# Moving the high/low split of the second output weight onto one engine, and reordering the first weight and token loads

A Trainium2 kernel in raw Bass, reviewed for correctness before it was run.

## The reference

~~~python
import numpy as np
import jax
import jax.numpy as jnp
def _softmax(x, axis=-1):
    return jax.nn.softmax(x, axis=axis)
def _gelu(x):
    return jax.nn.gelu(x, approximate=True)
def _silu(x):
    return jax.nn.silu(x)
def _sigmoid(x):
    return jax.nn.sigmoid(x)
def _layernorm(x, axis=-1, eps=1e-05):
    m = jnp.mean(x, axis=axis, keepdims=True)
    v = jnp.var(x, axis=axis, keepdims=True)
    return (x - m) / jnp.sqrt(v + eps)
def _scatter_add(tgt, idx, src, axis=0):
    return tgt.at[idx].add(src)
def _segment_sum(src, seg, n):
    return jax.ops.segment_sum(src, seg, n)
kernel_name = 'mk_xattn_seq_d2_seqx_r4_8c29da'
def setup_inputs(seed: int=0):
    np.random.seed(seed)
    _w = jnp.asarray
    def _rec_inputs():
        import jax
        import jax.numpy as jnp
        _rk = jax.random.key(seed)
        x = -0.0001177 + 0.9999 * jax.random.normal(jax.random.fold_in(_rk, 1), (2, 512, 320), jnp.float32)
        _lenS = 512 - jax.random.randint(jax.random.fold_in(_rk, 7), (2,), 0, max(1, 512 // 4) + 1, jnp.int32)
        _lenS2 = 1024 - jax.random.randint(jax.random.fold_in(_rk, 8), (2,), 0, max(1, 1024 // 4) + 1, jnp.int32)
        _ctx_768P = jax.random.normal(jax.random.fold_in(_rk, 11), (2, 16, 192), jnp.float32)
        _ctx_768c = jax.random.dirichlet(jax.random.fold_in(_rk, 511), 0.3 * jnp.ones((16,), jnp.float32), (2, 1024))
        _ctx_768t = jnp.einsum('bsk,bkd->bsd', _ctx_768c, _ctx_768P)
        _ctx_768t = _ctx_768t * jax.lax.rsqrt(jnp.mean(jnp.square(_ctx_768t)) + 1e-12) * 0.953939
        ctx_768 = 0.00217967 + 0.999525 * (_ctx_768t + 0.3 * jax.random.normal(jax.random.fold_in(_rk, 611), (2, 1024, 192), jnp.float32))
        return (x, ctx_768)
    x, ctx_768 = _rec_inputs()
    def _L0_xattn_setup():
        import jax, jax.numpy as jnp
        import numpy as np
        B, S, DM, DC = (16, 1024, 320, 192)
        N_AOE, N_IMG, N_DELTA = (16, 16, 16)
        ANAT_GATE, DIS_GATE, DELTA_SCALE = (0.5, 0.5, 1.0)
        def _heads(x, h):
            b, s, d = x.shape
            return x.reshape(b, s, h, d // h).transpose(0, 2, 1, 3)
        def _attend(q, k, v, scale):
            scores = jnp.einsum('bhqd,bhkd->bhqk', q, k) * scale
            probs = jax.nn.softmax(scores, axis=-1)
            return jnp.einsum('bhqk,bhkd->bhqd', probs, v)
        key = jax.random.key(seed)
        ks = jax.random.split(key, 9)
        def lin(k, fan_in, fan_out):
            return jax.random.normal(k, (fan_in, fan_out), jnp.float32) / np.sqrt(fan_in)
        return {'hidden_states': jax.random.normal(ks[0], (B, S, DM), jnp.float32), 'encoder_hidden_states': jax.random.normal(ks[1], (B, N_AOE + N_IMG + N_DELTA, DC), jnp.float32), 'w_q': lin(ks[2], DM, DM), 'w_k': lin(ks[3], DC, DM), 'w_v': lin(ks[4], DC, DM), 'w_k_dis': lin(ks[5], DC, DM), 'w_v_dis': lin(ks[6], DC, DM), 'w_out': lin(ks[7], DM, DM), 'b_out': jnp.zeros((DM,), jnp.float32), 'n_heads': 8}
    _L0_xattn_all = _L0_xattn_setup()
    _L0_xattn_in = {k: v for k, v in _L0_xattn_all.items() if k in ('w_q', 'w_k', 'w_v', 'w_k_dis', 'w_v_dis', 'w_out', 'b_out')}
    del _L0_xattn_all
    def _L1_xattn_setup():
        import jax, jax.numpy as jnp
        import numpy as np
        HEADS = 20
        NUM_AOE = 16
        NUM_IP = 16
        key = jax.random.key(seed)
        ks = jax.random.split(key, 7)
        B, Sq, H = (8, 1024, 320)
        Skv, C = (109, 192)
        scale = 0.02
        return {'hidden_states': jax.random.normal(ks[0], (B, Sq, H), jnp.float32), 'encoder_hidden_states': jax.random.normal(ks[1], (B, Skv, C), jnp.float32), 'Wq': jax.random.normal(ks[2], (H, H), jnp.float32) * scale, 'Wk': jax.random.normal(ks[3], (C, H), jnp.float32) * scale, 'Wv': jax.random.normal(ks[4], (C, H), jnp.float32) * scale, 'Wo': jax.random.normal(ks[5], (H, H), jnp.float32) * scale, 'bo': jnp.zeros((H,), jnp.float32)}
    _L1_xattn_all = _L1_xattn_setup()
    _L1_xattn_in = {k: v for k, v in _L1_xattn_all.items() if k in ('Wq', 'Wk', 'Wv', 'Wo', 'bo')}
    del _L1_xattn_all
    return {'x': x, 'ctx_768': ctx_768, 'L0_xattn_w_q': _L0_xattn_in['w_q'], 'L0_xattn_w_k': _L0_xattn_in['w_k'], 'L0_xattn_w_v': _L0_xattn_in['w_v'], 'L0_xattn_w_k_dis': _L0_xattn_in['w_k_dis'], 'L0_xattn_w_v_dis': _L0_xattn_in['w_v_dis'], 'L0_xattn_w_out': _L0_xattn_in['w_out'], 'L0_xattn_b_out': _L0_xattn_in['b_out'], 'L1_xattn_Wq': _L1_xattn_in['Wq'], 'L1_xattn_Wk': _L1_xattn_in['Wk'], 'L1_xattn_Wv': _L1_xattn_in['Wv'], 'L1_xattn_Wo': _L1_xattn_in['Wo'], 'L1_xattn_bo': _L1_xattn_in['bo']}
def reference(x, ctx_768, L0_xattn_w_q, L0_xattn_w_k, L0_xattn_w_v, L0_xattn_w_k_dis, L0_xattn_w_v_dis, L0_xattn_w_out, L0_xattn_b_out, L1_xattn_Wq, L1_xattn_Wk, L1_xattn_Wv, L1_xattn_Wo, L1_xattn_bo):
    import jax
    import jax.numpy as jnp
    def _L0_xattn_ref(hidden_states, encoder_hidden_states, w_q, w_k, w_v, w_k_dis, w_v_dis, w_out, b_out, n_heads):
        import jax, jax.numpy as jnp
        import numpy as np
        B, S, DM, DC = (16, 1024, 320, 192)
        N_AOE, N_IMG, N_DELTA = (16, 16, 16)
        ANAT_GATE, DIS_GATE, DELTA_SCALE = (0.5, 0.5, 1.0)
        def _heads(x, h):
            b, s, d = x.shape
            return x.reshape(b, s, h, d // h).transpose(0, 2, 1, 3)
        def _attend(q, k, v, scale):
            scores = jnp.einsum('bhqd,bhkd->bhqk', q, k) * scale
            probs = jax.nn.softmax(scores, axis=-1)
            return jnp.einsum('bhqk,bhkd->bhqd', probs, v)
        residual = hidden_states
        dh = DM // n_heads
        scale = 1.0 / np.sqrt(dh)
        dis_tok = encoder_hidden_states[:, :N_AOE, :]
        anat_tok = encoder_hidden_states[:, N_AOE:N_AOE + N_IMG, :]
        delta_tok = encoder_hidden_states[:, -N_DELTA:, :]
        q = _heads(hidden_states @ w_q, n_heads)
        z_anat = _attend(q, _heads(anat_tok @ w_k, n_heads), _heads(anat_tok @ w_v, n_heads), scale)
        z_dis = _attend(q, _heads(dis_tok @ w_k_dis, n_heads), _heads(dis_tok @ w_v_dis, n_heads), scale)
        z_delta = _attend(q, _heads(delta_tok @ w_k_dis, n_heads), _heads(delta_tok @ w_v_dis, n_heads), scale)
        z = ANAT_GATE * z_anat + DIS_GATE * z_dis + DELTA_SCALE * z_delta
        out = z.transpose(0, 2, 1, 3).reshape(hidden_states.shape[0], -1, DM)
        out = out @ w_out + b_out
        return out + residual
    def _L1_xattn_ref(hidden_states, encoder_hidden_states, Wq, Wk, Wv, Wo, bo):
        import jax, jax.numpy as jnp
        import numpy as np
        HEADS = 20
        NUM_AOE = 16
        NUM_IP = 16
        B, Sq, H = hidden_states.shape
        Skv = encoder_hidden_states.shape[1]
        head_dim = H // HEADS
        residual = hidden_states
        q = (hidden_states @ Wq).reshape(B, Sq, HEADS, head_dim).transpose(0, 2, 1, 3)
        k = (encoder_hidden_states @ Wk).reshape(B, Skv, HEADS, head_dim).transpose(0, 2, 1, 3)
        v = (encoder_hidden_states @ Wv).reshape(B, Skv, HEADS, head_dim).transpose(0, 2, 1, 3)
        scores = jnp.einsum('bhqd,bhkd->bhqk', q, k) / jnp.sqrt(jnp.asarray(head_dim, q.dtype))
        probs = jax.nn.softmax(scores, axis=-1)
        scale_aoe = jnp.asarray(1.0, probs.dtype)
        scale_ip = jnp.asarray(1.0, probs.dtype)
        idx = jnp.arange(Skv)
        scale_vector = jnp.where(idx < NUM_AOE, scale_aoe, 1.0)
        scale_vector = jnp.where(idx >= Skv - NUM_IP, scale_vector * scale_ip, scale_vector)
        probs = probs * scale_vector
        probs = probs / probs.sum(axis=-1, keepdims=True)
        out = jnp.einsum('bhqk,bhkd->bhqd', probs, v)
        out = out.transpose(0, 2, 1, 3).reshape(B, Sq, H)
        out = out @ Wo + bo
        return out + residual
    x = _L0_xattn_ref(x, ctx_768, L0_xattn_w_q, L0_xattn_w_k, L0_xattn_w_v, L0_xattn_w_k_dis, L0_xattn_w_v_dis, L0_xattn_w_out, L0_xattn_b_out, 8)
    x = _L1_xattn_ref(x, ctx_768, L1_xattn_Wq, L1_xattn_Wk, L1_xattn_Wv, L1_xattn_Wo, L1_xattn_bo)
    return x
_drawn_inputs = setup_inputs
def setup_inputs(seed=0):
    import zlib
    import numpy as np
    out = dict(_drawn_inputs(seed))
    spreads = {'L0_xattn_b_out': (0.0, 0.1), 'L1_xattn_bo': (0.0, 0.1)}
    factors = {'L1_xattn_Wq': 8.0, 'L1_xattn_Wk': 8.0}
    for name, (base, spread) in spreads.items():
        noise = np.random.default_rng([zlib.crc32(name.encode()), seed]).standard_normal(out[name].shape)
        drawn = base * np.exp(spread * noise) if base else spread * noise
        out[name] = jnp.asarray(drawn.astype(out[name].dtype))
    for name, factor in factors.items():
        out[name] = (out[name] * factor).astype(out[name].dtype)
    return out
~~~

## The kernel before

This version passed the check below.

Parts that the change does not touch are left out, as marked.

~~~python
import concourse.bass as bass
import itertools
import numpy as np
from concourse import mybir
from contextlib import ExitStack
ALU = mybir.AluOpType
ACT = mybir.ActivationFunctionType
AX = mybir.AxisListType
F32 = mybir.dt.float32
BF16 = mybir.dt.bfloat16
F32R = mybir.dt.float32r
def two_layer_cross_attention(nc, x, ctx_768, w_q0, w_k0, w_v0, w_kd0, w_vd0, w_out0, b_out0,
                              w_q1, w_k1, w_v1, w_o1, b_o1, out):
    B, SQ, DM = x.shape
    SK, DC = ctx_768.shape[1:]
    P = 128
    NT = B * SQ // P
    TB = NT // B
    NKT = SK // P
    H0, D0, NS, TOK = 8, 40, 3, 16
    SETS = (0, SK - TOK, TOK)
    KEY0 = NS * TOK
    COL0 = H0 * KEY0
    H1, D1, GH = 20, 16, 4
    GW = GH * D1
    GB = H1 // GH
    NG = B * GB
    CH = [(0, 128), (128, 128), (256, 64)]
    CC = [(0, 128), (128, 64)]
    HC = [(0, 3), (3, 3), (6, 2)]
    NPAIR = [(0, 0), (0, 1), (1, 0)]
    STK = len(NPAIR) * D1
    HALF = P // 2
    PAIRS = GH // 2
    SIDES = [(0, slice(0, STK)), (HALF, slice(HALF, HALF + STK))]
    PB = 4
    BUF = 4
    UNITS = GH * TB * 2
    NM = NG * UNITS
    STEPS = NG * NKT
    LOAD = 16 * 2 * 2 * len(NPAIR)
    EARLY = [("warm", 0, 8), ("xT", 0, 0), ("xT", 0, 1), ("tok",), ("xT", 0, 2), ("w", 0), ("warm", 1, 8), ("kvp", 0), ("kvp", 1), ("cT", 0),
# ... lines 43 to 59 left out
    POOL_FROM = 8
    LEAD = sum(u[0] == "m" for u in EARLY)
    X_AT = {4: ("neg", 1), 8: ("turn", 0), 11: ("neg", 2), 16: ("turn", 1), 21: ("neg", 3), 25: ("turn", 2), 29: ("neg", 4), 32: ("turn", 3),
# ... lines 63 to 65 left out
    M_COUNT = [5, 2, 3, 3, 5, 5, 4, 3,  5, 3, 4, 5, 3, 3, 3, 5,  5, 3, 3, 3, 5, 5, 3, 4,
               4, 4, 3, 3, 3, 4, 5, 4,  5, 4, 3, 4, 5, 3, 3, 3,  4, 5, 3, 3, 3, 5, 4, 4,
               5, 4, 3, 4, 4, 4, 4, 4,  4, 4, 4, 5, 4, 4, 5, 3,  5, 3, 3, 4, 3, 0, 0, 0,  0, 0, 0, 0, 0, 0, 0, 0]
    SPLIT = {5, 6, 15, 20, 30, 31, 36}
    M_FROM = [LEAD + sum(M_COUNT[:t]) for t in range(STEPS + 1)]
    WO1_AT = 48
    TAIL = [("res", 7), ("turnH", 0), ("turnH", 1), ("finA", 4), ("finA", 5), ("ftB", 0), ("ftB", 1), ("finA", 6), ("finA", 7),
            ("finB", 4), ("finB", 5), ("finB", 6), ("finB", 7)]
    LAST_M = max(t for t in range(STEPS) if M_COUNT[t])
    NEG_STEP = [max([t for t in range(STEPS) if M_FROM[t] < (g + 1) * UNITS], default=-1) for g in range(NG)]
    X_STEPS = {u: sorted(t for t in X_AT if X_AT[t] == u) for u in X_AT.values()}
    HELD = {t for at in X_STEPS.values() for t in range(at[0], at[-1] + 1)}
# ... lines 78 to 83 left out
    def place_all():
# ... lines 85 to 93 left out
        for t in range(STEPS):
            ms, m = list(range(M_FROM[t], M_FROM[t + 1])), GH * (t + 1)
            for h in range(max(GH, len(ms))):
                if h == 3 and t in X_AT and t == X_STEPS[X_AT[t]][0]:
                    placed(X_AT[t], 7)
                if h < len(ms):
                    placed(("m", ms[h]), next(m_ring))
                if h < GH and m < GH * STEPS:
# ... lines 102 to 109 left out
    place_all()
    order = [u for u in bank_of if u[0] in "kqv"]
    proj_no = {u: f for f, u in enumerate(order)}
    split_no = {u: k for k, u in enumerate(u for u in order if u[0] != "v")}
    k_parts = nc.dram_tensor("k_parts", [2, B * DM, SK], F32, kind="Internal").ap()
    q_parts = nc.dram_tensor("q_parts", [2, B * DM, SQ], F32, kind="Internal").ap()
    with ExitStack() as ctx:
        def sb(name, shape, dt=F32):
            return ctx.enter_context(nc.sbuf_tensor(name, shape, dt))
        def passing(*tensors):
            with ExitStack() as place:
                return [place.enter_context(nc.sbuf_tensor(name, shape, F32)) for name, shape in tensors]
        def sem(name):
            return ctx.enter_context(nc.semaphore(name))
        ident_f = sb("ident_f", [P, P])
        xs = sb("xs", [P, NT, DM])
        cs0, wq0, _, wk1, wv1, wout0 = passing(("cs0", [P, NKT, DC]), ("wq0", [P, 3, DM]), ("V_first_end", [P, 64]),
                                               ("wk1", [P, 2, DM]), ("wv1", [P, 2, DM]), ("wout0", [P, 3, DM]))
        V = sb("V", [P, NG, NKT, GW])
# ... lines 129 to 133 left out
        KS = [KSa[:, j, :, :] for j in range(3)]
        q0T0, x0T0 = passing(("q0T0", [P, 3, SQ]), ("x0T0", [P, 3, SQ]))
        QSa = sb("QS", [P, 3, PAIRS, SQ], F32R)
        QS = [QSa[:, j, :, :] for j in range(3)]
# ... lines 138 to 142 left out
        VS = sb("VS", [P, 2, NKT, GH, 2 * D1])
# ... lines 144 to 180 left out
        ps = ctx.enter_context(nc.psum_tensor("ps", [P, 8, 512], F32))
# ... lines 182 to 184 left out
        c_in = [sem(f"c_in{b}") for b in range(B)]
        tok_in, wq0_in, wk0_in, wv0_in, wout0_in = sem("tok_in"), sem("wq0_in"), sem("wk0_in"), sem("wv0_in"), sem("wout0_in")
        wq1_in, wk1_in, wv1_in, wo1_in, bias_in = sem("wq1_in"), sem("wk1_in"), sem("wv1_in"), sem("wo1_in"), sem("bias_in")
        id_step, id_ready, mask_step, mask_ready = sem("id_step"), sem("id_ready"), sem("mask_step"), sem("mask_ready")
        zero_ready, ones_ready, vs_ready = sem("zero_ready"), sem("ones_ready"), sem("vs_ready")
# ... lines 190 to 199 left out
        x1T_mm, x1T_copied, x1T_low, x1b_done = sem("x1T_mm"), sem("x1T_copied"), sem("x1T_low"), sem("x1b_done")
        w_high = sem("w_high")
        w_low = [sem(f"w_low{m}") for m in range(5)]
        proj_mm, v_copied = sem("proj_mm"), sem("v_copied")
        hi_done, lo_done, raw_done, pool_lo_done = sem("hi_done"), sem("lo_done"), sem("raw_done"), sem("pool_lo_done")
        stored = [sem(f"stored{k}") for k in range(len(split_no))]
        stack_in = [sem(f"stack_in{j}") for j in range(BUF)]
        v_staged, max_mm, max_done = sem("v_staged"), sem("max_mm"), sem("max_done")
# ... lines 208 to 219 left out
        block = ctx.enter_context(nc.Block())
        split_weights = [(wq0, wq0h, wq0l, 2, wq0_in), (wk1, wk1h, wk1l, 1, wk1_in), (wq1, wq1h, wq1l, 2, wq1_in),
                         (wv1, wv1h, wv1l, 1, wv1_in), (wo1, wo1h, wo1l, 2, wo1_in)]
        WQ0, WK1, WQ1, WV1, WO1 = range(5)
        SPLIT_BY_DVE = (WQ0, WK1, WQ1, WV1)
        def products(w_cols, wh, wl, x_cols, xh, xl):
            whole = wh.shape[1] - 1
            pairs = []
            for k in range(whole):
                pairs += [(wh[:, k, w_cols], xh[:, k, x_cols]), (wh[:, k, w_cols], xl[:, k, x_cols]), (wl[:, k, w_cols], xh[:, k, x_cols])]
            pairs += [(wh[:, whole, w_cols], xh[:, whole, x_cols]), (wl[:, whole, w_cols], xh[:, whole, x_cols])]
            return [(a.bitcast(F32R), b.bitcast(F32R)) for a, b in pairs]
        def outputs_over_sums(g, o):
            dst = attn[:, :, g, :].rearrange("p q (h d) -> p q h d", d=D1)
            o = o.rearrange("p (m c) -> p m c", c=2 * D1)[:, :, 0:D1].rearrange("p (q h) d -> p q h d", q=TB)
            return dst, o, o_rec[:, :].rearrange("p (q h) -> p q h", q=TB).unsqueeze(3).to_broadcast([P, TB, GH, D1])
        def load_weight(eng, dst, w, rows, s):
            whole, rest = w.shape[0] // rows, w.shape[0] % rows
            eng.dma_start(dst[0:rows, 0:whole, :], w[0:whole * rows, :].rearrange("(c p) n -> p c n", p=rows)).then_inc(s, 16)
            eng.dma_start(dst[0:rest, whole, :], w[whole * rows:, :]).then_inc(s, 16)
        def local(t):
            return slice(t % TB * P, (t % TB + 1) * P)
# ... lines 242 to 244 left out
        def _(sp):
            xv = x.rearrange("b (p t) n -> b p t n", p=P)
            cv = ctx_768.rearrange("b (p t) n -> b p t n", p=P)
            sp.dma_start(xs[:, 0:TB, :], xv[0]).then_inc(x_in[0], 16)
            load_weight(sp, wkd0, w_kd0, P, wk0_in)
            load_weight(sp, wk0, w_k0, P, wk0_in)
            load_weight(sp, wvd0, w_vd0, P, wv0_in)
            load_weight(sp, wv0, w_v0, P, wv0_in)
            sp.dma_start(cs0[:, :, :], cv[0]).then_inc(c_in[0], 16)
            load_weight(sp, wout0, w_out0, HC[0][1] * D0, wout0_in)
            sp.dma_start(xs[:, TB:NT, :], xv[1]).then_inc(x_in[1], 16)
            for dst, b in ((bias0, b_out0), (bias1, b_o1)):
                sp.dma_start(dst[:, :], b.partition_broadcast(P)).then_inc(bias_in, 16)
            load_weight(sp, wq1, w_q1, P, wq1_in)
            sp.dma_start(cs1[:, :, :], cv[1]).then_inc(c_in[1], 16)
            def store(u):
# ... lines 261 to 308 left out
                elif u[0] == "loadq":
                    load_q(u[1])
            for t in range(STEPS):
                g, kt = t // NKT, t % NKT
                u = X_AT.get(t - 1, ("",))
                u = u if t - 1 == X_STEPS.get(u, (0,))[-1] else ("",)
                if u[0] in ("k", "q"):
                    store(u)
                elif u[0] == "fin":
                    store_out(u[1])
                if t == NKT:
                    sp.wait_ge(q0_mm, 2 * 3)
                    load_weight(sp, wo1, w_o1, P, wo1_in)
                if t in X_AT and X_AT[t][0] == "neg":
                    max_rows(X_AT[t][1])
                if kt == 0 and g > 0 and g + BUF - 1 < NG:
                    load_k(g + BUF - 1)
                    load_q(g + BUF - 1)
            for t in range(TB, NT - 1):
                store_out(t)
            sp.wait_ge(out_done, 16 * NT)
        @block.gpsimd
        def _(pool):
            pool.memset(ident_f[:, :], 0.0).then_inc(id_step, 1)
            pool.memset(mask_k[:, :], 1.0).then_inc(mask_step, 1)
            pool.wait_ge(id_step, 1)
            pool.affine_select(out=ident_f[:, :], in_=ident_f[:, :], compare_op=ALU.not_equal, fill=1.0, base=0,
                               pattern=[[-1, P]], channel_multiplier=1).then_inc(id_ready, 1)
            mk = mask_k[:, :].rearrange("p (h k) -> p h k", h=3)
            mv = mask_v[:, :].rearrange("p (h k) -> p h k", h=3)
            pool.wait_ge(mask_step, 1)
            pool.affine_select(out=mk, in_=mk, compare_op=ALU.is_ge, fill=0.0, base=0,
                               pattern=[[-D0, 3], [0, KEY0]], channel_multiplier=1).then_inc(mask_step, 1)
            pool.wait_ge(mask_step, 2)
            pool.affine_select(out=mk, in_=mk, compare_op=ALU.is_ge, fill=0.0, base=D0 - 1,
                               pattern=[[D0, 3], [0, KEY0]], channel_multiplier=-1).then_inc(mask_step, 1)
            pool.wait_ge(mask_step, 3)
            pool.tensor_scalar(mask_v[:, :], mask_k[:, :], 0.5, None, ALU.mult).then_inc(mask_step, 1)
            pool.wait_ge(mask_step, 4)
            pool.tensor_scalar(mv[:, :, TOK:2 * TOK], mk[:, :, TOK:2 * TOK], 1.0, None, ALU.mult).then_inc(mask_ready, 1)
            pool.memset(kvs[:, :, :], 0.0).then_inc(zero_ready, 1)
            pool.memset(v0bd[:, :, :, :], 0.0).then_inc(zero_ready, 1)
            def add_bias0(b):
                pool.wait_ge(x_in[b], 16)
                pool.wait_ge(xT_mm, 3 * b + 3)
                pool.wait_ge(bias_in, 32)
                xb = xs[:, b * TB:(b + 1) * TB, :]
                pool.tensor_tensor(xb, xb, bias0[:, :].unsqueeze(1).to_broadcast([P, TB, DM]), ALU.add).then_inc(xb_done, 1)
            def normalise0(t):
                pool.wait_ge(rec0_done, t + 1)
                e = d0[:, t % 4, :].rearrange("p (g k) -> p g k", k=TOK)
                rb = rec0[:, t % 2, :].unsqueeze(2).to_broadcast([P, H0 * NS, TOK])
                pool.tensor_tensor(e, e, rb, ALU.mult).then_inc(norm0_done, 1)
            def add_bias1(t):
                pool.wait_ge(x1T_mm, t + 1)
                pool.tensor_tensor(xs[:, t, :], xs[:, t, :], bias1[:, :], ALU.add).then_inc(x1b_done, 1)
            def weight_low(m):
                w, high, low, whole, _ = split_weights[m]
                n = CH[2][1]
                pool.wait_ge(w_high, 3 * m + 3)
                pool.tensor_tensor(low[:, 0:whole, :].bitcast(F32R), w[:, 0:whole, :], high[:, 0:whole, :], ALU.subtract).then_inc(w_low[m], 1)
                pool.wait_ge(w_low[m], 1)
                pool.tensor_tensor(low[0:n, whole, :].bitcast(F32R), w[0:n, whole, :], high[0:n, whole, :], ALU.subtract).then_inc(w_low[m], 1)
                pool.wait_ge(w_low[m], 2)
                pool.tensor_tensor(low[n:2 * n, whole, :].bitcast(F32R), w[0:n, whole, :], high[0:n, whole, :], ALU.subtract).then_inc(w_low[m], 1)
                pool.wait_ge(w_low[m], 3)
            def ones(j):
                pool.memset(KS[j].bitcast(F32), 1.0).then_inc(ones_ready, 1)
            def neg_parts(g):
                pool.wait_ge(neg_made, g + 1)
                if g:
                    pool.wait_ge(mT_mm, g)
                high, low = (neg_p[:, :, a, :, :].rearrange("x s p q -> x p q s") for a in range(2))
                pool.tensor_copy(high.bitcast(F32R), neg[:, :, :, :]).then_inc(neg_high, 1)
                pool.wait_ge(neg_high, g + 1)
                pool.tensor_tensor(low, neg[:, :, :, :], high, ALU.subtract).then_inc(neg_done, 1)
            def lower_part(u):
                k = split_no[u]
                n = CH[u[2]][1]
                pool.wait_ge(hi_done, k + 1)
                pool.wait_ge(raw_done, k - POOL_FROM + 1)
                pool.tensor_tensor(parts[0:n, k % PB, 1, :].bitcast(F32R), parts[0:n, k % PB, 1, :], parts[0:n, k % PB, 0, :],
                                   ALU.subtract).then_inc(pool_lo_done, 1)
            def take_part(u):
                if u[0] in ("k", "q") and split_no[u] >= POOL_FROM:
                    lower_part(u)
                elif u[0] == "m" and u[1] % UNITS == UNITS - 1:
                    neg_parts(u[1] // UNITS)
                elif u[0] == "w" and u[1] not in SPLIT_BY_DVE:
                    weight_low(u[1])
                elif u[0] == "n0":
                    normalise0(u[1])
                elif u[0] == "x1T":
                    add_bias1(u[1])
                    if u[1] == NT - 1:
                        ones(3)
                        pool.memset(VS[:, :, :, :, :], 1.0).then_inc(vs_ready, 1)
                elif u == ("xT", 1, 2):
                    add_bias0(1)
            add_bias0(0)
            pool.wait_ge(kv0_mm, 2)
            ones(0)
            for u in EARLY:
                take_part(u)
                if u == ("w", WQ1):
                    pool.wait_ge(v0bd_made, 3)
                    pool.wait_ge(w_low[WQ1], 3)
                    ones(1)
                    pool.wait_ge(q0_mm, 3)
                    ones(2)
            def stage_v(g):
                pool.wait_ge(v_copied, (g // GB + 1) * NKT)
                if g >= 2:
                    pool.wait_ge(pv_mm, (g - 1) * NKT)
                src = V[:, g, :, :].rearrange("p k (h d) -> p k h d", h=GH)
                pool.tensor_copy(VS[:, g % 2, :, :, 0:D1], src).then_inc(v_staged, 1)
            def final_parts(t):
                raw = parts[:, t % 2, 0, 0:2 * P].rearrange("p (c n) -> p c n", c=2)
                last = parts[0:64, t % 2, 0, 2 * P:3 * P]
                pool.wait_ge(fT_copied, 2 * t + 2)
                if t >= 2:
                    pool.wait_ge(fin_mm, t - 1)
                pool.tensor_copy(oT[:, t % 2, 0:2, :].bitcast(F32R), raw).then_inc(fT_high, 1)
                pool.tensor_copy(oT[0:64, t % 2, 2, :].bitcast(F32R), last).then_inc(fT_high, 1)
                pool.wait_ge(fT_high, 2 * t + 2)
                pool.tensor_tensor(oTl[:, t % 2, :, :].bitcast(F32R), raw, oT[:, t % 2, 0:2, :], ALU.subtract).then_inc(fT_low, 1)
                pool.wait_ge(fT_low, 2 * t + 1)
                pool.tensor_tensor(oT[64:P, t % 2, 2, :].bitcast(F32R), last, oT[0:64, t % 2, 2, :], ALU.subtract).then_inc(fT_low, 1)
                pool.wait_ge(fT_low, 2 * t + 2)
            def final(t):
                pool.wait_ge(fin_copied, t + 1)
                pool.wait_ge(x1b_done, t + 1)
                pool.tensor_tensor(xs[:, t, :], parts[:, 2 + t % 2, 0, 0:DM], xs[:, t, :], ALU.add).then_inc(first_added, 1)
            def divide(g):
                pool.wait_ge(turned_copied, g + 1)
                pool.wait_ge(o_rec_done, g + 1)
                pool.tensor_tensor(*outputs_over_sums(g, o_turned[:, :]), ALU.mult).then_inc(o_norm, 1)
            pool.wait_ge(vs_ready, 1)
            stage_v(0)
            for t in range(STEPS):
                g, kt = t // NKT, t % NKT
                if kt == 2 and g > 0:
                    divide(g - 1)
                if kt == 5 and g + 1 < NG:
                    stage_v(g + 1)
                if t == WO1_AT:
                    weight_low(WO1)
                if t in [n for n in NEG_STEP if n >= 0]:
                    neg_parts(NEG_STEP.index(t))
                if t in X_AT and t == X_STEPS[X_AT[t]][-1]:
                    u = X_AT[t]
                    if u[0] in ("k", "q") and split_no[u] >= POOL_FROM:
                        lower_part(u)
                    elif u[0] == "ft":
                        final_parts(u[1])
                    elif u[0] == "fin":
                        final(u[1])
        @block.scalar
        def _(act):
            load_weight(act, wq0, w_q0, P, wq0_in)
            for n, t0 in enumerate(SETS):
                act.dma_start(tok[n * TOK:(n + 1) * TOK, :, :], ctx_768[:, t0:t0 + TOK, :].rearrange("b t n -> t b n")).then_inc(tok_in, 16)
            act.wait_ge(id_ready, 1)
            act.activation(first_exp[:, :], ident_f[:, 0:1], ACT.Exp)
            def weight_high(m):
                w, high, low, whole, w_in = split_weights[m]
                n = CH[2][1]
                act.wait_ge(w_in, 32)
                act.copy(high[:, 0:whole, :].bitcast(F32R), w[:, 0:whole, :]).then_inc(w_high, 1)
                act.copy(high[0:n, whole, :].bitcast(F32R), w[0:n, whole, :]).then_inc(w_high, 1)
                act.copy(high[n:2 * n, whole, :].bitcast(F32R), w[0:n, whole, :]).then_inc(w_high, 1)
            def x_high_part(b, c):
                n = CH[c][1]
                act.wait_ge(xT_mm, 3 * b + c + 1)
                act.copy(x0T[b][0:n, c, :].bitcast(F32R), ps[0:n, bank_of["xT", b, c], :]).then_inc(x_high, 1)
            def copy_q0(b, c):
                n = HC[c][1] * D0
                act.wait_ge(q0_mm, 3 * b + c + 1)
                act.copy(q0T[b][0:n, c, :], ps[0:n, bank_of["q0", b, c], :]).then_inc(q0_copied, 1)
            def copy_u(b, k):
                act.wait_ge(u_mm, 3 * b + k + 1)
                act.copy(U[:, b, k, :].bitcast(F32R), ps[:, bank_of["U", b, k], 0:DM]).then_inc(u_copied, 1)
            def context_high(v):
                c = v % 2
                n = CC[c][1]
                act.wait_ge(cT_mm, v + 1)
                act.copy(cT[v // 4][0:n, c, key_half(v)].bitcast(F32R), ps[0:n, bank_of["cT", v], :]).then_inc(cT_copied, 1)
            def copy_kv0(kv):
                act.wait_ge(kv0_mm, kv + 1)
                act.wait_ge(zero_ready, 1)
                for b in range(B):
                    rows = slice(b * HALF, b * HALF + KEY0)
                    act.copy(kvs[rows, kv, :], ps[rows, bank_of["kvp", kv], 0:DM]).then_inc(kv_copied, 1)
            def exp0(t):
                act.wait_ge(sub0_done, t + 1)
                act.activation(d0[:, t % 4, :], d0[:, t % 4, :], ACT.Exp, scale=float(D0) ** -0.5).then_inc(exp0_done, 1)
            def copy_pT(t):
                act.wait_ge(pT_mm, t + 1)
                if t >= 2:
                    act.wait_ge(x1_mm, t - 1)
                act.copy(pT[:, t % 2, :].bitcast(F32R), ps[:, bank_of["pT", t], 0:COL0]).then_inc(pT_copied, 1)
            def x1_high(t):
                act.wait_ge(x1T_mm, t + 1)
                bank = ps[:, bank_of["x1T", t], :]
                act.copy(xT[t // TB][:, 0:2, local(t)].bitcast(F32R), bank[:, 0:2 * P].rearrange("p (c n) -> p c n", c=2)).then_inc(x1T_copied, 1)
                act.copy(xT[t // TB][0:64, 2, local(t)].bitcast(F32R), bank[0:64, 2 * P:3 * P]).then_inc(x1T_copied, 1)
            def take_v(u):
                act.wait_ge(proj_mm, proj_no[u] + 1)
                g0 = u[1] * GB
                act.copy(V[:, g0:g0 + GB, u[2], :], ps[:, bank_of[u], 0:DM].rearrange("p (g n) -> p g n", g=GB)).then_inc(v_copied, 1)
            def take_high(u):
                k = split_no[u]
                n = CH[u[2]][1]
                act.wait_ge(proj_mm, proj_no[u] + 1)
                if k >= PB:
                    act.wait_ge(stored[k - PB], 16)
                act.copy(parts[0:n, k % PB, 0, :].bitcast(F32R), ps[0:n, bank_of[u], :]).then_inc(hi_done, 1)
                if k >= POOL_FROM:
                    act.copy(parts[0:n, k % PB, 1, :], ps[0:n, bank_of[u], :]).then_inc(raw_done, 1)
            def copy_mT(g):
                act.wait_ge(mT_mm, g + 1)
                if g:
# ... lines 531 to 569 left out
                act.copy(o_raw[:, cols], ps[:, bank_of["pv", NG - 1], cols]).then_inc(o_half, 1)
            def copy_last_chunk(h):
                act.wait_ge(oB_mm, h + 1)
                act.wait_ge(s_mm, (NG - 3) * NKT * GH)
                act.copy(oB[0:64, h * 2 * P:(h + 1) * 2 * P], ps[0:64, bank_of["ftB", h], 0:2 * P]).then_inc(oB_copied, 1)
            def copy_last_sums(t):
                act.wait_ge(finB_mm, t - TB + 1)
                act.copy(xs[:, t, :], ps[:, bank_of["finA", t], 0:DM]).then_inc(last_copied, 1)
                act.wait_ge(last_copied, 1)
                act.dma_start(out.rearrange("b (p t) n -> b t p n", t=TB)[t // TB, t % TB], xs[:, t, :]).then_inc(out_done, 16)
            def leave(u):
                if u[0] == "w":
                    weight_high(u[1])
                elif u[0] == "ftB":
                    copy_last_chunk(u[1])
                elif u[0] == "xT":
                    x_high_part(u[1], u[2])
                elif u[0] == "kvp":
                    copy_kv0(u[1])
                elif u[0] == "q0":
                    copy_q0(u[1], u[2])
                    if u == ("q0", 0, 0):
                        load_weight(act, wk1, w_k1, P, wk1_in)
                        load_weight(act, wv1, w_v1, P, wv1_in)
                elif u[0] == "U":
                    copy_u(u[1], u[2])
                elif u[0] == "cT":
                    context_high(u[1])
                elif u[0] == "e0":
                    exp0(u[1])
                elif u[0] == "pT":
                    copy_pT(u[1])
                elif u[0] == "x1T":
                    x1_high(u[1])
                elif u[0] in ("k", "q"):
                    take_high(u)
                elif u[0] == "v":
                    take_v(u)
                elif u[0] == "neg":
                    copy_mT(u[1])
                elif u[0] == "turn":
                    copy_turned(u[1])
                elif u[0] == "ft":
                    copy_final(u[1])
                elif u[0] == "fin":
                    copy_sums(u[1])
            for u in EARLY:
                leave(u)
            for h in range(GH):
                exp(h)
            for t in range(STEPS):
                g, kt = t // NKT, t % NKT
                if kt == 0 and g > 0:
                    copy_o(g - 1)
                if t + 1 < STEPS:
                    for h in range(GH):
                        exp(GH * (t + 1) + h)
                if t in X_AT and t == X_STEPS[X_AT[t]][-1]:
                    leave(X_AT[t])
                if t == WO1_AT:
                    act.wait_ge(proj_mm, len(order))
                    weight_high(WO1)
            for h in range(2):
                copy_half(h)
            for u in TAIL:
                if u[0] == "ftB":
                    leave(u)
                elif u == ("finB", NT - 1):
                    copy_last_sums(u[1])
        @block.vector
        def _(dve):
            def x_low_part(b, c):
                n = CH[c][1]
                low = x0Tl[b][:, c, :] if c < 2 else x0T[b][n:2 * n, 2, :]
                dve.wait_ge(x_high, 3 * b + c + 1)
                dve.tensor_tensor(low.bitcast(F32R), ps[0:n, bank_of["xT", b, c], :], x0T[b][0:n, c, :], ALU.subtract).then_inc(x_low, 1)
            def weight_low(m):
                w, high, low, whole, _ = split_weights[m]
                n = CH[2][1]
                dve.wait_ge(w_high, 3 * m + 3)
                dve.tensor_tensor(low[:, 0:whole, :].bitcast(F32R), w[:, 0:whole, :], high[:, 0:whole, :], ALU.subtract).then_inc(w_low[m], 1)
                dve.tensor_tensor(low[0:n, whole, :].bitcast(F32R), w[0:n, whole, :], high[0:n, whole, :], ALU.subtract).then_inc(w_low[m], 1)
                dve.tensor_tensor(low[n:2 * n, whole, :].bitcast(F32R), w[0:n, whole, :], high[0:n, whole, :], ALU.subtract).then_inc(w_low[m], 1)
            def context_low(v):
                c = v % 2
                n = CC[c][1]
                dve.wait_ge(cT_copied, v + 1)
                low = cTl[v // 4][:, 0, key_half(v)] if c == 0 else cT[v // 4][n:2 * n, 1, key_half(v)]
                dve.tensor_tensor(low.bitcast(F32R), ps[0:n, bank_of["cT", v], :], cT[v // 4][0:n, c, key_half(v)],
                                  ALU.subtract).then_inc(cT_low, 1)
            def block_diagonal(kv):
                made, mask = ((k0bd_made, mask_k), (v0bd_made, mask_v))[kv]
                dve.wait_ge(mask_ready, 1)
                dve.wait_ge(kvT_mm, kv + 1)
                if kv:
                    dve.wait_ge(zero_ready, 2)
                for c, (h0, nh) in enumerate(HC):
                    n = nh * D0
                    src = ps[0:n, bank_of["kvT", kv], c * P:(c + 1) * P].rearrange("p (b k) -> p b k", b=B)[:, :, 0:KEY0]
                    dst = v0bd[0:n, c, :, h0 * KEY0:(h0 + nh) * KEY0] if kv else k0bd[0:n, c, :, 0:nh * KEY0]
                    dve.tensor_tensor(dst.rearrange("p b (h k) -> p b h k", h=nh),
                                      src.unsqueeze(2).to_broadcast([n, B, nh, KEY0]),
                                      mask[0:n, 0:nh * KEY0].rearrange("p (h k) -> p h k", h=nh).unsqueeze(1).to_broadcast([n, B, nh, KEY0]),
                                      ALU.mult).then_inc(made, 1)
            def below_max0(t):
                sc = ps[:, bank_of["s0", t], 0:COL0].rearrange("p (g k) -> p g k", k=TOK)
                dve.wait_ge(s0_mm, t + 1)
                dve.tensor_reduce(max0[:, t % 2, :], sc, AX.X, ALU.max).then_inc(max0_done, 1)
                dve.wait_ge(max0_done, t + 1)
                if t >= 4:
                    dve.wait_ge(pT_mm, t - 3)
                dve.tensor_tensor(d0[:, t % 4, :].rearrange("p (g k) -> p g k", k=TOK), sc,
                                  max0[:, t % 2, :].unsqueeze(2).to_broadcast([P, H0 * NS, TOK]),
                                  ALU.subtract).then_inc(sub0_done, 1)
            def u_low_part(b, k):
                dve.wait_ge(u_copied, 3 * b + k + 1)
                dve.tensor_tensor(Ul[:, b, k, :].bitcast(F32R), ps[:, bank_of["U", b, k], 0:DM], U[:, b, k, :], ALU.subtract).then_inc(u_low, 1)
            def pT_low_part(t):
                dve.wait_ge(pT_copied, t + 1)
                dve.tensor_tensor(pTl[:, t % 2, :].bitcast(F32R), ps[:, bank_of["pT", t], 0:COL0], pT[:, t % 2, :], ALU.subtract).then_inc(pT_low, 1)
            def invert0(t):
# ... lines 691 to 815 left out
        def _(pe):
            def mm_chain(dst, pairs, s=None):
                for n, (l, r) in enumerate(pairs):
                    m = pe.matmul(dst, l, r, start=(n == 0), stop=(n == len(pairs) - 1))
                if s is not None:
                    m.then_inc(s, 1)
# ... lines 822 to 971 left out
            def chain_part(dst, pairs, s, part, parts_in):
                for n in range(len(pairs) * part // parts_in, len(pairs) * (part + 1) // parts_in):
                    m = pe.matmul(dst, *pairs[n], start=(n == 0), stop=(n == len(pairs) - 1))
                if part == parts_in - 1:
                    m.then_inc(s, 1)
            def project(u, part=0, parts_in=1):
# ... lines 978 to 986 left out
                if u[0] == "v":
                    pairs = products(slice(0, DM), wv1h, wv1l, slice(c * P, (c + 1) * P), cT[b], cTl[b])
                    chain_part(ps[:, bank, 0:DM], [(x_part, w_part) for w_part, x_part in pairs], proj_mm, part, parts_in)
                elif u[0] == "k":
                    r0, n = CH[c]
                    pairs = products(slice(r0, r0 + n), wk1h, wk1l, slice(u[3] * 512, u[3] * 512 + 512), cT[b], cTl[b])
                    chain_part(ps[0:n, bank, :], pairs, proj_mm, part, parts_in)
                else:
                    r0, n = CH[c]
                    chain_part(ps[0:n, bank, :], products(slice(r0, r0 + n), wq1h, wq1l, slice(0, SQ), xT[b], xTl[b]), proj_mm, part, parts_in)
            def neg_rows(g):
                pe.wait_ge(neg_done, g + 1)
# ... lines 999 to 1013 left out
            def final_mm(t, part=0, parts_in=1):
                bank = bank_of["fin", t]
                if part == 0:
                    pe.wait_ge(w_low[WO1], 3)
                    pe.wait_ge(fT_low, 2 * t + 2)
                    free_bank(("fin", t))
# ... lines 1020 to 1031 left out
            def chunk_products(c, t, bank, first, last):
                high, low = (oA[c][:, a, local(t)] for a in range(2))
                pe.matmul(ps[:, bank, 0:DM], high, wo1h[:, c, :].bitcast(F32R), start=first, stop=False)
                pe.matmul(ps[:, bank, 0:DM], low, wo1h[:, c, :].bitcast(F32R), start=False, stop=False)
                return pe.matmul(ps[:, bank, 0:DM], high, wo1l[:, c, :].bitcast(F32R), start=False, stop=last)
            def first_chunk(t):
                pe.wait_ge(w_low[WO1], 3)
                pe.wait_ge(fC_low, 1)
                bank = free_bank(("finC", t))
# ... lines 1041 to 1149 left out
            for t in range(STEPS):
                ms, m = range(M_FROM[t], M_FROM[t + 1]), GH * (t + 1)
                def pair(h):
                    n = ms[h] if h < len(ms) else 1
                    if h < len(ms) and n % 2 == 0:
                        max_scores(n)
                    if h < GH and t + 1 < STEPS:
                        scores(m + h)
                    if h < len(ms) and n % 2:
                        max_scores(n)
                halves = t in SPLIT
# ... lines 1161 to 1164 left out
                at = X_STEPS[X_AT[t]] if t in X_AT else []
                part = (at.index(t), len(at)) if len(at) > 1 else ()
                if at and t <= LAST_M:
                    unit(X_AT[t], *part)
                for h in range(3, max(GH, len(ms))):
                    pair(h)
                if at and t > LAST_M:
# ... lines 1172 to 1175 left out
_INS = ['x', 'ctx_768', 'L0_xattn_w_q', 'L0_xattn_w_k', 'L0_xattn_w_v', 'L0_xattn_w_k_dis', 'L0_xattn_w_v_dis',
        'L0_xattn_w_out', 'L0_xattn_b_out', 'L1_xattn_Wq', 'L1_xattn_Wk', 'L1_xattn_Wv', 'L1_xattn_Wo', 'L1_xattn_bo']
_OUTS = [((2, 512, 320), 'float32')]
def kernel(**inputs):
# ... lines 1180 to 1185 left out
    for name in _INS:
        a = _np.ascontiguousarray(inputs[name])
        arrays[f"in_{name}_dram"] = a
        args.append(nc.dram_tensor(f"in_{name}_dram", a.shape, _mybir.dt.from_np(a.dtype), kind="ExternalInput").ap())
    for i, (shape, dtype) in enumerate(_OUTS):
        dt = _mybir.dt.from_np(_np.dtype(dtype))
        args.append(nc.dram_tensor(f"out_{i}_dram", shape, dt, kind="ExternalOutput").ap())
    two_layer_cross_attention(nc, *args)
    r = _run(nc, [arrays], core_ids=[0])
    got = tuple(r.results[0][f"out_{i}_dram"] for i in range(len(_OUTS)))
    return got[0]
~~~

## The change

The high part of the second layer's output weight is now rounded on GpSimd, directly before GpSimd computes the low part. This takes three copies and a wait on the last projections out of the ScalarE stream, which is busy with exponentials at that point. The ScalarE queue also issues the three token loads before the first query weight, because the token path is needed early in the prologue.

~~~diff
--- before.py
+++ after.py
@@ -364,8 +364,14 @@
                 pool.tensor_tensor(xs[:, t, :], xs[:, t, :], bias1[:, :], ALU.add).then_inc(x1b_done, 1)
             def weight_low(m):
                 w, high, low, whole, _ = split_weights[m]
                 n = CH[2][1]
+                if m == WO1:
+                    pool.wait_ge(wo1_in, 32)
+                    pool.wait_ge(proj_mm, len(order))
+                    pool.tensor_copy(high[:, 0:whole, :].bitcast(F32R), w[:, 0:whole, :]).then_inc(w_high, 1)
+                    pool.tensor_copy(high[0:n, whole, :].bitcast(F32R), w[0:n, whole, :]).then_inc(w_high, 1)
+                    pool.tensor_copy(high[n:2 * n, whole, :].bitcast(F32R), w[0:n, whole, :]).then_inc(w_high, 1)
                 pool.wait_ge(w_high, 3 * m + 3)
                 pool.tensor_tensor(low[:, 0:whole, :].bitcast(F32R), w[:, 0:whole, :], high[:, 0:whole, :], ALU.subtract).then_inc(w_low[m], 1)
                 pool.wait_ge(w_low[m], 1)
                 pool.tensor_tensor(low[0:n, whole, :].bitcast(F32R), w[0:n, whole, :], high[0:n, whole, :], ALU.subtract).then_inc(w_low[m], 1)
@@ -464,11 +470,11 @@
                     elif u[0] == "fin":
                         final(u[1])
         @block.scalar
         def _(act):
-            load_weight(act, wq0, w_q0, P, wq0_in)
             for n, t0 in enumerate(SETS):
                 act.dma_start(tok[n * TOK:(n + 1) * TOK, :, :], ctx_768[:, t0:t0 + TOK, :].rearrange("b t n -> t b n")).then_inc(tok_in, 16)
+            load_weight(act, wq0, w_q0, P, wq0_in)
             act.wait_ge(id_ready, 1)
             act.activation(first_exp[:, :], ident_f[:, 0:1], ACT.Exp)
             def weight_high(m):
                 w, high, low, whole, w_in = split_weights[m]
@@ -625,11 +631,8 @@
                     for h in range(GH):
                         exp(GH * (t + 1) + h)
                 if t in X_AT and t == X_STEPS[X_AT[t]][-1]:
                     leave(X_AT[t])
-                if t == WO1_AT:
-                    act.wait_ge(proj_mm, len(order))
-                    weight_high(WO1)
             for h in range(2):
                 copy_half(h)
             for u in TAIL:
                 if u[0] == "ftB":
~~~

## The check

The check is the build for the chip, then a run in the instruction-level simulator with its race detector on. The run must end, and the outputs must be finite and agree with the reference within bounds. The ways it can end:

A. it passes
B. a data race: two accesses to the same memory (SBUF, PSUM or DRAM) that nothing orders, a PSUM bank conflict among them
C. a semaphore race: a wait that different increments can meet, or an increment or clear that is not ordered with a wait and can change what the wait sees
D. deadlock or hang: instructions wait on each other for ever, whether the build finds the cycle, the simulator stops, or the run times out
E. NaN or inf turns up in an output or on the way
F. wrong values: finite, but they differ from the reference by more than the check allows
G. a read of memory that was never written or still holds another tile's data, or an access out of bounds
H. the build refuses the kernel: no space, an operand or instruction that the hardware rules do not allow, or a check of the builder such as low-precision accumulation
I. the chip stops the program with an error

## The review, before the run

**`w_high` now has two producers.** ScalarE still increments it three times for each of `WQ0`, `WK1`, `WQ1` and `WV1`, which gives 12. GpSimd adds three for `WO1`, which gives 15. GpSimd then waits `w_high >= 3 * 4 + 3 = 15`, so every increment is needed and none can stand in for another.

The danger would be a GpSimd increment satisfying a VectorE wait for 3, 6, 9 or 12 too early. GpSimd first executes `pool.wait_ge(proj_mm, len(order))`. `order` holds 6 k, 3 q and 8 v units per batch, so 34 in all, and each unit increments `proj_mm` once. The last PE increment comes after PE has consumed all four split weights. Those were finished by VectorE's `weight_low`, which starts with the `w_high` wait. Every VectorE wait, and every ScalarE increment, therefore precedes the first GpSimd increment. The PE waits on `w_low` inside `project` are in omitted lines, but the version before needs them too.

**Data order inside the split.**
- `wo1` is loaded by SP with two DMAs of 16. GpSimd now waits `wo1_in` at 32 itself, so the raw weight has landed.
- The three copies write disjoint parts of `wo1h`, so they need no order among themselves.
- The subtractions read `wo1h` only after `w_high` reaches 15. That covers GpSimd's cores not being ordered by program order, as the Trainium skill's "GPSIMD Engine Reference" requires.
- PE reads `wo1h` and `wo1l` after `pe.wait_ge(w_low[WO1], 3)`. All three `w_low` increments follow the `w_high` wait, so the high part is covered too.

**Reused memory under `wo1h` and `wo1l`.** Their allocation is in omitted lines, and the retained `proj_mm` wait suggests they lie over projection operands. Such operands (split weights, `cT`, `xT`, earlier attention tiles) are written by ScalarE, VectorE or GpSimd and then read by PE. A PE completion at 34 covers both the writes and the reads.

What is lost is ScalarE program order up to step 48. That matters only if the old occupant were touched by ScalarE without PE seeing it before the last projection. The recent ScalarE outputs, `parts`, `V` and the exponentials, stay in use after step 48, so they are poor candidates for aliasing. This is the place that deserves the least trust.

**Order removed from ScalarE.** ScalarE still observes `proj_mm >= 34` when it drains the last projection, through `act.wait_ge(proj_mm, proj_no[u] + 1)` in `take_v` or `take_high`. Later GpSimd work has its own waits on ScalarE: `fT_copied` in `final_parts`, `fin_copied` in `final`, `turned_copied` in `divide` and `v_copied` in `stage_v`. In `final_mm` and `first_chunk`, PE waits on the parts semaphores and calls `free_bank`, so it does not lean on ScalarE's position.

**Deadlock.** Before, GpSimd at step 48 waited for ScalarE, which waited for `proj_mm` and `wo1_in`. Now GpSimd waits for those two directly, at the same point of its loop, and ScalarE waits for less. The new wait graph is weaker. `weight_low(WO1)` runs once, since `("w", m)` units on GpSimd exclude `SPLIT_BY_DVE` and `WO1` is handled at `WO1_AT`.

**Reordered DMAs.** The three token loads still give `tok_in` 48 and the two weight loads give `wq0_in` 32. Neither semaphore is shared, and consumers wait on totals. `tok` and `wq0` are separate destinations, and the moved code depends on nothing computed between them.

**Build rules and numerics.** GpSimd `tensor_copy` into an `F32R` view is already used in `neg_parts` and `final_parts`. A write at partition 64 from inputs at partition 0 is already done by GpSimd in the low split. All operands are in SBUF. The low part is the raw weight minus the high part actually written, so the pair still sums to the weight. `order`, `proj_mm` and `wo1_in` are all in the enclosing scope. The high copies cover the same three regions as before, 0:128 over two chunks, 0:64 and 64:128, so nothing is left unwritten.

Chances: A 0.89, B 0.05, C 0.02, D 0.01, E 0.005, F 0.01, G 0.005, H 0.01, I 0.00.

Forecast: A

## The result

The version failed with a data race.

~~~text
RaceCondition: Serialization hazard (Pool instruction with Q7 core 4 writing SBUF partitions 64-79 then Pool instruction with Q7 core 0 writing SBUF partitions 64-79): the earlier instruction is Pool instruction #74 and engine Pool is only synchronized with Pool instructions through #71 when the current instruction issues; two Q7 cores both reading, or both writing, the same 16 SBUF partitions at the same time can corrupt data and hang the Pool engine (seen on trn2 hardware). Make the Pool engine wait for the earlier instruction's completion before it issues the current one.
Earlier instruction:
I-496 :  PL TensorCopy wait:S[proj_mm]>=34 out=[dt.float32r@wo1h_set:[[960, 128], [1, 640]]] in=[dt.float32@wo1_set:[[960, 128], [1, 640]]]  update:S[w_high]++1
Current instruction:
I-498 :  PL TensorCopy out=[dt.float32r@wo1h_set+62080:[[960, 64], [1, 320]]] in=[dt.float32@wo1_set+640:[[960, 64], [1, 320]]]  update:S[w_high]++1
~~~

## The repair

A later version passed the same check. Against the failing version:

~~~diff
--- before.py
+++ after.py
@@ -363,19 +363,21 @@
                 pool.wait_ge(x1T_mm, t + 1)
                 pool.tensor_tensor(xs[:, t, :], xs[:, t, :], bias1[:, :], ALU.add).then_inc(x1b_done, 1)
             def weight_low(m):
                 w, high, low, whole, _ = split_weights[m]
                 n = CH[2][1]
                 if m == WO1:
                     pool.wait_ge(wo1_in, 32)
                     pool.wait_ge(proj_mm, len(order))
                     pool.tensor_copy(high[:, 0:whole, :].bitcast(F32R), w[:, 0:whole, :]).then_inc(w_high, 1)
+                    pool.wait_ge(w_high, 3 * m + 1)
                     pool.tensor_copy(high[0:n, whole, :].bitcast(F32R), w[0:n, whole, :]).then_inc(w_high, 1)
+                    pool.wait_ge(w_high, 3 * m + 2)
                     pool.tensor_copy(high[n:2 * n, whole, :].bitcast(F32R), w[0:n, whole, :]).then_inc(w_high, 1)
                 pool.wait_ge(w_high, 3 * m + 3)
                 pool.tensor_tensor(low[:, 0:whole, :].bitcast(F32R), w[:, 0:whole, :], high[:, 0:whole, :], ALU.subtract).then_inc(w_low[m], 1)
                 pool.wait_ge(w_low[m], 1)
                 pool.tensor_tensor(low[0:n, whole, :].bitcast(F32R), w[0:n, whole, :], high[0:n, whole, :], ALU.subtract).then_inc(w_low[m], 1)
                 pool.wait_ge(w_low[m], 2)
                 pool.tensor_tensor(low[n:2 * n, whole, :].bitcast(F32R), w[0:n, whole, :], high[0:n, whole, :], ALU.subtract).then_inc(w_low[m], 1)
                 pool.wait_ge(w_low[m], 3)
             def ones(j):
~~~

## Why

The fault lies between the first and third copies that the change adds to GpSimd's `weight_low` for `WO1`. It is not a clash of bytes. Two Q7 cores may write the same 16 SBUF partitions at the same time.

The first copy is `pool.tensor_copy(high[:, 0:whole, :].bitcast(F32R), w[:, 0:whole, :])`. It covers all 128 partitions, columns 0 to 639. This is I-496 in the message, `[[960, 128], [1, 640]]`. Inputs and outputs start at partition 0, so core 4 writes partitions 64-79.

The third copy is `pool.tensor_copy(high[n:2 * n, whole, :].bitcast(F32R), w[0:n, whole, :])` with `n = 64`. This is I-498. Its output offset is 62080 = 64 * 960 + 640, which is partition 64, column 640, over 64 partitions and 320 columns. Its input starts at partition 0.

The message names "Q7 core 0 writing SBUF partitions 64-79", so here core 0 does not write its usual partitions 0-15: the cores are either counted from the start of the instruction's partitions or follow its input, which starts at 0. By either reading, cores 0 to 3 write partitions 64-127, which cores 4 to 7 write in the first copy.

Between the two stands only the second copy, on `high[0:n, whole, :]`, and no wait. Each copy increments `w_high`, but the first wait that sees those increments is `pool.wait_ge(w_high, 3 * m + 3)`, after all three. At I-498 the engine was synchronised only through Pool instruction #71, while I-496 is #74. Nothing keeps core 0 from starting I-498 while core 4 is still in I-496.

ScalarE's `weight_high` held the same three copies without waits, and that version passed. The eight-core hazard came with the change of engine.

The repair adds two waits. `pool.wait_ge(w_high, 3 * m + 2)` before the third copy removes the reported pair. For `m = 4` its value is 14. ScalarE's four other weights give 12, and those were in before the `proj_mm` wait passed, so 14 requires the completion of both the first and the second copy. This is a cure: the wait is met by increments on the copies themselves, and it holds I-498 back until I-496 has finished.

`pool.wait_ge(w_high, 3 * m + 1)`, value 13, separates the first and second copies. Both start at partition 0, so core k handles the same partitions in each, and the reported kind of clash does not arise. `final_parts` supports this. Its copies into `oT[:, t % 2, 0:2, :]` and `oT[0:64, t % 2, 2, :]` follow each other with no wait in the version that passed. With the 14 wait in place, the 13 wait therefore looks unnecessary for this fault, but a version with only the 14 wait was not run.

The moved `load_weight(act, wq0, w_q0, P, wq0_in)`, the block removed from ScalarE, and the waits on `wo1_in` and `proj_mm` are all unchanged by the repair. They stand in a version that passes, so they are not the cause.

## On a chip

Yes, it may do harm: the tool's message says that two Q7 cores writing the same 16 partitions at once can corrupt data and hang the Pool engine, "seen on trn2 hardware". The Trainium skill's "GPSIMD Engine Reference" supports the missing order, since a core starts the next Pool instruction when its own share of the last one is done. No chip run of this kernel is shown, so how often the two copies would really overlap is open.

## The review in hindsight

The review forecast A and gave B 0.05. The step that failed is "The three copies write disjoint parts of `wo1h`, so they need no order among themselves." It assumed that GpSimd copies conflict only on shared bytes, and did not work out which core writes which partitions.

It did recall that the cores are not ordered by program order, but applied that only to the subtractions that read `wo1h`, not to the copies against each other.

It also came close with "A write at partition 64 from inputs at partition 0 is already done by GpSimd in the low split", and used that only to show that the operand form is legal. In that precedent the shifted subtraction is directly preceded by `pool.wait_ge(w_low[m], 2)`. In `final_parts` the shifted write is preceded by `pool.wait_ge(fT_low, 2 * t + 1)`. VectorE's `weight_low` does the same three subtractions with no waits between them. Setting the two `weight_low` bodies side by side would have raised the question whether GpSimd needs waits which code moved from ScalarE does not carry.

The place it trusted least, memory reuse under `wo1h`, was not where the check failed.

## What to carry to other kernels

When work moves to GpSimd from ScalarE or VectorE, check the order of each GpSimd instruction against every earlier one that no wait has yet covered, not just the one directly before it, even where their bytes are disjoint. For each instruction, list which core touches which 16 partitions. If the engine's existing code has waits between similar instructions and another engine's copy of it has none, find out what those waits are for before adding code without them.
